# A change to a kernel

A Trainium2 kernel in Tile for eight cores. Each change is traced through the code before it is run; then its result is given, and at the end why.

## The inputs

From the reference program:

~~~python
kernel_name = 'mk_adj_resnorm_d2_adj_r2_fa58e3'
~~~

The reference program's inputs, by name, type and shape, before any split over the cores:

~~~text
x: bfloat16 [128, 128, 128]
adj: bfloat16 [128, 128]
L0_gnn_Wg0: bfloat16 [128, 128]
L0_gnn_bg0: bfloat16 [128]
L0_gnn_Wg1: bfloat16 [128, 128]
L0_gnn_bg1: bfloat16 [128]
L0_gnn_Wih: bfloat16 [4, 512, 128]
L0_gnn_Whh: bfloat16 [4, 512, 128]
L0_gnn_bih: bfloat16 [4, 512]
L0_gnn_bhh: bfloat16 [4, 512]
L1_gnn_W1: bfloat16 [256, 128]
L1_gnn_b1: bfloat16 [256]
L1_gnn_g1: bfloat16 [256]
L1_gnn_be1: bfloat16 [256]
L1_gnn_W2: bfloat16 [128, 256]
L1_gnn_b2: bfloat16 [128]
L1_gnn_g2: bfloat16 [128]
L1_gnn_be2: bfloat16 [128]
~~~

## The kernel

This version passes the check below.

~~~python
import contextlib
import math
import concourse.bass as bass
from concourse import mybir
from concourse.libnrt import (
    PhysicalAddress,
    get_dma_mask_from_physical,
    logical_to_physical_core_id,
)
from concourse.masks import make_identity
BF = mybir.dt.bfloat16
F32 = mybir.dt.float32
I32 = mybir.dt.int32
ALU = mybir.AluOpType
ACTF = mybir.ActivationFunctionType
ENG = mybir.EngineType
AX = mybir.AxisListType
NB = 16
T = 128
D = 128
NROW = NB * T
NTOT = 8 * NROW
EPS = 1e-5
CHUNK = (2, 3, 0, 1)
GW = 256
SKEW = 1
NOP = "nop"
PRE = "pre"
WAIT = 0
LAG = 2
def input_shard_spec():
    return {"x": (("core_a", "core_b", "hbm"), None, None)}
def _phys(logical, arm):
    return logical_to_physical_core_id(logical, arm.node_id_4, trn_type="TRN2")
def kernel(tc, ins, outs):
    nc = tc.nc
    out = outs[0]
    V, S, P, G = nc.vector, nc.scalar, nc.tensor, nc.gpsimd
    keep = tc.keep_in_program_order
    with tc.sbuf_pool(name="const", bufs=1) as cp, tc.sbuf_pool(
        name="work", bufs=4
    ) as wp:
        pools = {}
        stack = contextlib.ExitStack()
        def ptile(nm):
            return pools["a"].tile([128, 2, 512], F32, name=nm, tag="L", bufs=3)
        def ftile(nm):
            return pools["a"].tile([128, 512], F32, name=nm, tag="F", bufs=2)
        def btile(nm):
            return pools["b"].tile([128, 512], F32, name=nm, tag="B")
        def mtile(nm):
            return pools["b"].tile([128, 512], F32, name=nm, tag="M", bufs=2)
        adj = cp.tile([128, 128], BF, name="adj")
        xs = [cp.tile([128, 4, D], BF, name=f"xs{k}") for k in range(4)]
        wg = cp.tile([128, 2, 128], BF, name="wg")
        bg = cp.tile([128, 2, 128], BF, name="bg")
        wih = [cp.tile([128, 4, 128], BF, name=f"wih{p}") for p in range(4)]
        whh = [None] + [cp.tile([128, 4, 128], BF, name=f"whh{p}") for p in range(1, 4)]
        bias = cp.tile([128, 4, 4, 128], BF, name="bias")
        w1 = cp.tile([128, 2, 128], BF, name="w1")
        w2 = cp.tile([128, 2, 128], BF, name="w2")
        gb = cp.tile([1, 6, 128], BF, name="gb")
        ones = cp.tile([128, 512], BF, name="ones")
        idf = cp.tile([128, 128], F32, name="idf")
        idb = cp.tile([128, 128], BF, name="idb")
        epsc = cp.tile([128, 1], F32, name="epsc")
        mhalf = cp.tile([128, 4], F32, name="mhalf")
        warm = cp.tile([128, 1], F32, name="warm")
        x_t = ins["x"].rearrange("b t d -> t b d")
        def wload(dst, nm, p):
            keep(nc.sync.dma_start(out=dst[p][:], in_=ins[nm][p, :, :].rearrange("(q j) h -> q j h", j=4)))
        nc.sync.dma_start(out=adj[:], in_=ins["adj"][:, :])
        nc.scalar.dma_start(out=xs[0][:], in_=x_t[:, 0:4, :])
        nc.sync.dma_start(out=wg[:, 0, :], in_=ins["L0_gnn_Wg0"][:, :])
        nc.scalar.dma_start(out=xs[1][:], in_=x_t[:, 4:8, :])
        cen = cp.tile([128, 128], BF, name="cen")
        with tc.manual_schedule(engines={ENG.DVE, ENG.Pool, ENG.Activation}):
            make_identity(nc, idf[:])
            V.memset(epsc[:], EPS)
            V.memset(ones[:], 1.0)
            V.memset(bg[:], 0.0)
            V.memset(mhalf[:], -0.5)
            V.tensor_copy(idb[:], idf[:])
            G.memset(bias[:], 0.0)
            S.activation(warm[:], epsc[:], ACTF.Sigmoid)
        nc.sync.dma_start(out=bg[0:1, 0, :], in_=ins["L0_gnn_bg0"][:].unsqueeze(0))
        nc.sync.dma_start(out=wg[:, 1, :], in_=ins["L0_gnn_Wg1"][:, :])
        nc.sync.dma_start(out=bg[0:1, 1, :], in_=ins["L0_gnn_bg1"][:].unsqueeze(0))
        wload(wih, "L0_gnn_Wih", 0)
        nc.sync.dma_start(out=xs[2][:], in_=x_t[:, 8:12, :])
        keep(nc.sync.dma_start(out=xs[3][:], in_=x_t[:, 12:16, :]))
        for r, nm in ((0, "L0_gnn_bih"), (1, "L0_gnn_bhh")):
            keep(nc.sync.dma_start(
                out=bias[r : r + 1, :, :, :].rearrange("o p g h -> o (p g h)"),
                in_=ins[nm][:, :].flatten().unsqueeze(0),
            ))
        keep(nc.sync.dma_start(out=w1[:], in_=ins["L1_gnn_W1"].rearrange("(k p) d -> p k d", p=128)))
        for p in (1, 2, 3):
            wload(wih, "L0_gnn_Wih", p)
            wload(whh, "L0_gnn_Whh", p)
        nc.sync.dma_start(out=w2[:], in_=ins["L1_gnn_W2"].rearrange("o (k h) -> o k h", k=2))
        nc.sync.dma_start(out=gb[:, 0:2, :], in_=ins["L1_gnn_g1"].rearrange("(o k h) -> o k h", o=1, k=2))
        nc.sync.dma_start(out=gb[:, 2:4, :], in_=ins["L1_gnn_be1"].rearrange("(o k h) -> o k h", o=1, k=2))
        nc.sync.dma_start(out=gb[:, 4, :], in_=ins["L1_gnn_g2"][:].unsqueeze(0))
        nc.sync.dma_start(out=gb[:, 5, :], in_=ins["L1_gnn_be2"][:].unsqueeze(0))
        cen4 = cp.tile([128, 4, 128], BF, name="cen4")
        sel1 = cp.tile([32, 4], F32, name="sel1")
        sel2 = cp.tile([16, 2], F32, name="sel2")
        recv1 = cp.tile([32, 128], F32, name="recv1")
        recv2 = cp.tile([16, 128], F32, name="recv2")
        recv = cp.tile([128, 4, 7, 512], BF, name="recv")
        with tc.collective(
            replica_groups=[list(range(8))],
            shared_outs=[recv1[:], recv2[:], recv[:]],
            sems=7,
        ) as cc:
            pools["a"] = stack.enter_context(tc.psum_pool(name="psa", bufs=4))
            pw = ptile("pwarm")
            def spin(n):
                for _ in range(n):
                    keep(P.matmul(pw[:, 0, :], lhsT=ones[:, 0:128], rhs=ones[:], start=True, stop=True))
            spin(5)
            p0 = ftile("p0")
            adjT_ps = p0[:].bitcast(BF)[:, 0:128]
            keep(P.transpose(adjT_ps, adj[:], idb[:]))
            adjT = cp.tile([128, 128], BF, name="adjT")
            V.tensor_copy(adjT[:], adjT_ps)
            spin(1)
            p1 = ftile("p1")
            keep(P.matmul(p1[:, 0:128], lhsT=ones[:, 0:128], rhs=adjT[:], start=True, stop=True))
            rsum = cp.tile([128, 128], BF, name="rsum")
            bg1 = cp.tile([128, 128], F32, name="bg1")
            V.tensor_copy(rsum[:], p1[:, 0:128])
            spin(1)
            wihT = [cp.tile([128, 4, 128], BF, name=f"wihT{p}") for p in range(4)]
            whhT = [None] + [cp.tile([128, 4, 128], BF, name=f"whhT{p}") for p in range(1, 4)]
            w1T = cp.tile([128, 2, 128], BF, name="w1T")
            w2T = cp.tile([128, 2, 128], BF, name="w2T")
            def wtrans(pv, dst, src):
                for j in range(4):
                    P.transpose(pv[:, j * 128 : (j + 1) * 128], src[:, j, :], idb[:])
                pw = pv[:, 0:512].rearrange("h (j g m) -> h g m j", j=4, g=4)
                dw = dst[:].rearrange("h s (m j) -> h s m j", j=4)
                return (dw, pw)
            def wcopy(dw, pw):
                V.tensor_scalar(dw[:, 0], pw[:, 2], 2.0, None, ALU.mult)
                V.tensor_copy(dw[:, 1], pw[:, 3])
                V.tensor_copy(dw[:, 2:4], pw[:, 0:2])
            def busy(t, n):
                for _ in range(n):
                    keep(P.matmul(t[:, :], lhsT=idb[:], rhs=ones[:], start=True, stop=True))
            hT = [cp.tile([128, 4, T], BF, name=f"hT{k}") for k in range(4)]
            xc = [cp.tile([128, 4, D], BF, name=f"xc{k}") for k in range(4)]
            x1 = [cp.tile([128, 4, D], BF, name=f"x1_{k}") for k in range(4)]
            z = [cp.tile([128, 2, 512], BF, name=f"z{k}") for k in range(4)]
            bst1 = cp.tile([128, 2, 4, 6], F32, name="bst1")
            ahT = cp.tile([128, 128], BF, name="ahT")
            aff = cp.tile([128, 6], F32, name="aff")
            rsq = 1.0 / math.sqrt(128.0)
            def lstm_step(st, k, p, j, bs):
                nb = len(bs)
                nw = T // p
                N = nb * nw
                win = hT[k][:, bs[0] : bs[0] + nb, 0 : nw * p].rearrange("h b (i p) -> h b i p", p=p)
                src = win[:, :, :, j]
                ns = 3 if j == 0 else 4
                if j == 0:
                    yield PRE
                ps = ptile("pl").rearrange("p a b -> p (a b)")
                def gate(s):
                    return ps[:, s * GW : s * GW + N]
                for s in range(ns):
                    P.matmul(gate(s), lhsT=wihT[p - 1][:, s, :], rhs=src, start=(s % 2 == 0), stop=False)
                    P.matmul(
                        gate(s), lhsT=bias[:, p - 1, CHUNK[s], :], rhs=ones[:, 0:N],
                        start=False, stop=(j == 0 and s in (1, 2)),
                    )
                if j > 0:
                    yield PRE
                    for s in range(4):
                        P.matmul(
                            gate(s), lhsT=whhT[p - 1][:, s, :], rhs=st["h"][:, 0:N], start=False, stop=(s % 2 == 1)
                        )
                gt = wp.tile([128, 4, GW], BF, name="gt", bufs=6)
                pv = ps.rearrange("p (s n) -> p s n", s=4)
                S.activation(gt[:, 0:ns, 0:N], pv[:, 0:ns, 0:N], ACTF.Sigmoid)
                def finish():
                    c = wp.tile([128, GW], BF, name="c", bufs=8)
                    if j == 0:
                        V.scalar_tensor_tensor(c[:, 0:N], gt[:, 0, 0:N], 0.5, gt[:, 2, 0:N], ALU.subtract, ALU.mult)
                    else:
                        t1 = wp.tile([128, GW], BF, name="t1")
                        t2 = wp.tile([128, GW], BF, name="t2")
                        V.tensor_tensor(t1[:, 0:N], gt[:, 3, 0:N], st["c"][:, 0:N], ALU.mult)
                        V.scalar_tensor_tensor(t2[:, 0:N], gt[:, 0, 0:N], 0.5, gt[:, 2, 0:N], ALU.subtract, ALU.mult)
                        V.tensor_tensor(c[:, 0:N], t1[:, 0:N], t2[:, 0:N], ALU.add)
                    th = wp.tile([128, GW], BF, name="th")
                    S.activation(th[:, 0:N], c[:, 0:N], ACTF.Tanh, scale=2.0)
                    if j == p - 1:
                        V.tensor_tensor(
                            src, gt[:, 1, 0:N].rearrange("p (b i) -> p b i", b=nb),
                            th[:, 0:N].rearrange("p (b i) -> p b i", b=nb), ALU.mult,
                        )
                    else:
                        h = wp.tile([128, GW], BF, name="h", bufs=8)
                        V.tensor_tensor(h[:, 0:N], gt[:, 1, 0:N], th[:, 0:N], ALU.mult)
                        st["h"] = h
                    st["c"] = c
                yield finish
            def front(k, h):
                fb = [128, 2, 128]
                ps = ftile("pu")
                for i in range(2):
                    P.matmul(
                        ps[:, i * 128 : (i + 1) * 128], lhsT=xs[k][:, 2 * h + i, :], rhs=adjT[:],
                        start=(i == 0), stop=(i == 1),
                    )
                uT = wp.tile([128, 256], BF, name="uT")
                if h == 0:
                    yield lambda: V.tensor_copy(uT[:], ps[:, 0:256])
                else:
                    yield lambda: S.activation(uT[:], ps[:, 0:256], ACTF.Copy)
                ps2 = ptile("ph")
                P.matmul(ps2[:, 0, 0:256], lhsT=bg[:, 0, :], rhs=rsum[:].unsqueeze(1).to_broadcast(fb), start=True, stop=False)
                P.matmul(ps2[:, 0, 0:256], lhsT=wg[:, 0, :], rhs=uT[:], start=False, stop=True)
                h0 = wp.tile([128, 256], BF, name="h0")
                yield lambda: S.activation(h0[:], ps2[:, 0, 0:256], ACTF.Relu)
                if k == 0 and h == 0:
                    pb1 = ftile("pb1")
                    P.matmul(pb1[:, 0:128], lhsT=ones[:, 0:128], rhs=bg[:, 1, :], start=True, stop=True)
                    V.tensor_copy(bg1[:], pb1[:, 0:128])
                ps3 = ftile("pv")
                for i in range(2):
                    sl = slice(i * 128, (i + 1) * 128)
                    P.matmul(ps3[:, sl], lhsT=h0[:, sl], rhs=wg[:, 1, :], start=(i == 0), stop=(i == 1))
                vv = wp.tile([128, 256], BF, name="vv")
                yield lambda: V.tensor_tensor(
                    vv[:].rearrange("p (b h) -> p b h", b=2), ps3[:, 0:256].rearrange("p (b h) -> p b h", b=2),
                    bg1[:].unsqueeze(1).to_broadcast(fb), ALU.add,
                )
                ps4 = ptile("pf4")
                for i in range(2):
                    sl = slice(i * 128, (i + 1) * 128)
                    P.matmul(ps4[:, 0, sl], lhsT=vv[:, sl], rhs=adjT[:], start=(i == 0), stop=(i == 1))
                hv = hT[k][:, 2 * h : 2 * h + 2, :].rearrange("p b t -> p (b t)")
                yield lambda: S.activation(hv, ps4[:, 0, 0:256], ACTF.Relu)
            late = []
            def stream(k):
                fb = [128, 4, 128]
                halves = [front(k, h) for h in range(2)]
                for _ in range(4):
                    for f in halves:
                        yield next(f)
                for h in range(2):
                    yield from lstm_step({}, k, 1, 0, (2 * h, 2 * h + 1))
                for p in (2, 3, 4):
                    if p == 3:
                        xm = wp.tile([128, 4], F32, name="xm")
                        tr = wp.tile([128, 4, 64], F32, name="tr")
                        G.tensor_tensor(tr[:], xs[k][:, :, 0:64], xs[k][:, :, 64:128], ALU.add)
                        for n in (32, 16, 8, 4, 2):
                            G.tensor_tensor(tr[:, :, 0:n], tr[:, :, 0:n], tr[:, :, n : 2 * n], ALU.add)
                        G.tensor_tensor(xm[:].unsqueeze(2), tr[:, :, 0:1], tr[:, :, 1:2], ALU.add)
                        G.tensor_scalar(xm[:], xm[:], 1.0 / 128, None, ALU.mult)
                        G.tensor_tensor(xc[k][:], xs[k][:], xm[:].unsqueeze(2).to_broadcast([128, 4, D]), ALU.subtract)
                    st = {}
                    for j in range(p):
                        yield from lstm_step(st, k, p, j, (0, 1, 2, 3))
                for _ in range(WAIT):
                    yield NOP
                last = ptile("py3") if k == 3 else None
                py = last[:, 0, :] if k == 3 else ftile("py")[:]
                P.matmul(py[:, :], lhsT=idb[:], rhs=xc[k][:], start=True, stop=False)
                for i in range(4):
                    P.matmul(py[:, i * 128 : (i + 1) * 128], lhsT=hT[k][:, i, :], rhs=cen[:], start=False, stop=(i == 3))
                ms = wp.tile([128, 4], F32, name="ms")
                rms = wp.tile([128, 4], F32, name="rms")
                def sumsq():
                    for i in range(4):
                        sl = slice(i * 128, (i + 1) * 128)
                        jk = wp.tile([128, 128], BF, name="jk")
                        S.activation(jk[:], py[:, sl], ACTF.Square, scale=rsq, accum_out=ms[:, i : i + 1])
                    G.tensor_scalar(ms[:], ms[:], EPS, None, ALU.add)
                    G.tensor_tensor(rms[:], ms[:], mhalf[:], ALU.pow)
                yield sumsq
                if k < 3:
                    yield NOP
                if k == 3:
                    while pend:
                        pend.pop(0)[1]()
                keep(V.tensor_tensor(
                    x1[k][:], py[:, :].rearrange("p (b d) -> p b d", b=4),
                    rms[:].unsqueeze(2).to_broadcast(fb), ALU.mult,
                ))
                if k == 3:
                    late.pop(0)()
                    late.pop(0)()
                pa = last[:, 1, :] if k == 3 else ftile("pa")[:]
                for i in range(4):
                    P.matmul(pa[:, i * 128 : (i + 1) * 128], lhsT=x1[k][:, i, :], rhs=ahT[:], start=True, stop=True)
                ag = wp.tile([128, 512], BF, name="ag")
                yield lambda: keep(S.activation(ag[:], pa[:, :], ACTF.Copy))
                if k == 2:
                    pz = [ftile("pz2")[:] for _ in range(2)]
                else:
                    pz2 = ptile("pz")
                    pz = [pz2[:, q, :] for q in range(2)]
                for q in range(2):
                    P.matmul(pz[q], lhsT=w1T[:, q, :], rhs=ag[:], start=True, stop=True)
                def zcopy():
                    if k == 2:
                        for q in range(2):
                            keep(S.activation(z[k][:, q, :], pz[q], ACTF.Copy))
                    else:
                        keep(S.activation(z[k][:], pz2[:], ACTF.Copy))
                def stats(q):
                    ins = V.bn_stats(bst1[:, q, k, :], pz[q])
                    if (k, q) != (1, 0):
                        keep(ins)
                def zout():
                    stats(0)
                    if k == 1:
                        late.insert(0, lambda: stats(1))
                    else:
                        stats(1)
                    late.append(zcopy)
                    if k == 3:
                        while late:
                            late.pop(0)()
                        keep(S.activation(warm[:], epsc[:], ACTF.Sqrt))
                yield zout
            def weights():
                ps = ftile("pw0")
                a0 = wtrans(ps[:].bitcast(BF), wihT[0], wih[0])
                def fin0():
                    S.activation(a0[0][:, 0], a0[1][:, 2], ACTF.Copy, scale=2.0)
                    S.activation(a0[0][:, 1], a0[1][:, 3], ACTF.Copy)
                    S.activation(a0[0][:, 2:4], a0[1][:, 0:2], ACTF.Copy)
                yield fin0
                keep(V.tensor_scalar(bias[0:2, :, 2, :], bias[0:2, :, 2, :], 2.0, None, ALU.mult))
                for _ in range(3):
                    yield NOP
                for p in (1, 2, 3):
                    for dst, src in ((wihT, wih), (whhT, whh)):
                        ps = ftile("pw")
                        a = wtrans(ps[:].bitcast(BF), dst[p], src[p])
                        yield lambda a=a: wcopy(*a)
                ps = ftile("pw")
                pb = ps[:].bitcast(BF)
                for n, wt in enumerate((w1[:, 0, :], w1[:, 1, :], w2[:, 0, :], w2[:, 1, :])):
                    P.transpose(pb[:, n * 128 : (n + 1) * 128], wt, idb[:])
                def fin():
                    V.tensor_copy(w1T[:].rearrange("p a b -> p (a b)"), pb[:, 0:256])
                    V.tensor_copy(w2T[:].rearrange("p a b -> p (a b)"), pb[:, 256:512])
                yield fin
                keep(V.tensor_scalar(cen[:], idf[:], -1.0 / 128, None, ALU.add))
                for j in range(4):
                    G.tensor_copy(cen4[:, j, :], cen[:])
                for sel, n in ((sel1, 4), (sel2, 2)):
                    keep(V.tensor_reduce(sel[:], idf[0 : 8 * n, 0 : 8 * n].rearrange("p (r n) -> p n r", n=n), AX.X, ALU.add))
                    V.tensor_scalar(sel[:], sel[:], 0.125, None, ALU.mult)
                rs = cp.tile([128, 4], F32, name="rs")
                junk = cp.tile([128, 128], F32, name="junk")
                adi = cp.tile([128, 128], F32, name="adi")
                dg = cp.tile([128, 128], F32, name="dg")
                keep(V.tensor_reduce(rs[:, 0:1], adj[:], AX.X, ALU.add))
                keep(V.tensor_reduce(rs[:, 1:2], adjT[:], AX.X, ALU.add))
                keep(V.tensor_tensor(junk[:], adj[:], idf[:], ALU.mult))
                V.tensor_reduce(rs[:, 2:3], junk[:], AX.X, ALU.add)
                V.tensor_tensor(rs[:, 0:1], rs[:, 0:1], rs[:, 1:2], ALU.add)
                V.tensor_tensor(rs[:, 0:1], rs[:, 0:1], rs[:, 2:3], ALU.subtract)
                G.tensor_tensor(adi[:], adj[:], idf[:], ALU.add)
                dinv = rs[:, 3:4]
                G.tensor_scalar(rs[:, 0:1], rs[:, 0:1], 1.0, None, ALU.add)
                G.tensor_tensor(dinv, rs[:, 0:1], mhalf[:, 0:1], ALU.pow)
                yield lambda: V.tensor_scalar(dg[:], idf[:], dinv, None, ALU.mult)
                p2 = ftile("p2")
                P.matmul(p2[:, 0:128], lhsT=adi[:], rhs=dg[:], start=True, stop=True)
                for n in range(6):
                    P.matmul(p2[:, 128 + n : 129 + n], lhsT=gb[:, n, :], rhs=ones[0:1, 0:1], start=True, stop=True)
                def fin2():
                    V.tensor_scalar(ahT[:], p2[:, 0:128], dinv, None, ALU.mult)
                    V.tensor_copy(aff[:], p2[:, 128:134])
                yield fin2
            gens = [stream(k) for k in range(4)] + [weights()]
            start = [SKEW * k for k in range(4)] + [3]
            live = [True] * 5
            pend = []
            rnd = 0
            with contextlib.nullcontext():
                cur = [None] * 5
                def flush(k):
                    while any(q == k for q, _ in pend):
                        pend.pop(0)[1]()
                def ahead(k):
                    if live[k] and cur[k] is None:
                        flush(k)
                        cur[k] = next(gens[k], False)
                        live[k] = cur[k] is not False
                while any(live):
                    turn = [k for k in range(5) if live[k] and rnd >= start[k]]
                    for n, k in enumerate(turn):
                        ahead(k)
                        ahead(turn[(n + 1) % len(turn)])
                        if not live[k]:
                            continue
                        fb = next(gens[k]) if cur[k] == PRE else cur[k]
                        cur[k] = None
                        if fb != NOP:
                            pend.append((k, fb))
                        while len(pend) > LAG:
                            pend.pop(0)[1]()
                    rnd += 1
                while pend:
                    pend.pop(0)[1]()
            mv1 = cp.tile([128, 2, 2], F32, name="mv1")
            for q in range(2):
                V.bn_aggr(mv1[:, q, :], bst1[:, q, :, :])
            for q in range(2):
                V.scalar_tensor_tensor(
                    mv1[:, q, 1:2], mv1[:, q, 0:1], mv1[:, q, 0:1], mv1[:, q, 1:2], ALU.mult, ALU.add
                )
            pg = ftile("pg")
            P.matmul(pg[0:4, 0:128], lhsT=mv1[:].rearrange("p a b -> p (a b)"), rhs=idf[:], start=True, stop=True)
            st1 = cp.tile([4, 128], F32, name="st1")
            V.tensor_copy(st1[:], pg[0:4, 0:128])
            n1 = cc.remote_dma_broadcast_einops(recv1[:], st1[:], remote_sem=cc.sems[5], repeat="R p f -> S (R p) f")
            stack.close()
            pools["b"] = stack.enter_context(tc.psum_pool(name="psb", bufs=6))
            x1T = [cp.tile([128, 512], BF, name=f"x1T{k}") for k in range(4)]
            def turn(k):
                pt = btile("pt")
                pv = pt[:].bitcast(BF)
                for i in range(4):
                    keep(P.transpose(pv[:, i * 128 : (i + 1) * 128], x1[k][:, i, :], idb[:]))
                return pv[:, 0:512]
            S.activation(x1T[0][:], turn(0), ACTF.Copy)
            V.tensor_copy(x1T[1][:], turn(1))
            def deviation(mean, ex2, n, nm):
                nm2 = cp.tile([128, n], F32, name=nm + "a")
                std = cp.tile([128, n], F32, name=nm + "c")
                for q in range(n):
                    V.tensor_scalar(nm2[:, q : q + 1], mean[:, q : q + 1], mean[:, q : q + 1], -1.0, ALU.mult, ALU.mult)
                for q in range(n):
                    V.tensor_scalar(std[:, q : q + 1], ex2[:, q : q + 1], nm2[:, q : q + 1], 0.0, ALU.add, ALU.max)
                S.activation(std[:], std[:], ACTF.Sqrt, bias=epsc[:])
                V.reciprocal(std[:], std[:])
                return std
            cc.wait_inc(cc.sems[5], n1, acquire=[recv1[:]])
            pr = mtile("pr")
            px = mtile("px")
            P.matmul(pr[:, 0:4], lhsT=recv1[:], rhs=sel1[:], start=True, stop=True)
            x1Tp = [turn(2), turn(3)]
            busy(px, 4)
            mean1, ex1 = (pr[:, 0:4].rearrange("p (q a) -> p a q", a=2)[:, i, :] for i in range(2))
            rstd1 = deviation(mean1, ex1, 2, "bn1")
            m1 = cp.tile([128, 2], F32, name="m1")
            nm1 = cp.tile([128, 1], F32, name="nm1")
            V.tensor_copy(m1[:], mean1)
            V.tensor_scalar(nm1[:], mean1[:, 0:1], -1.0, None, ALU.mult)
            sc1 = cp.tile([128, 2], F32, name="sc1")
            sh1 = cp.tile([128, 1], F32, name="sh1")
            ns1 = cp.tile([128, 1], F32, name="ns1")
            V.tensor_tensor(sc1[:], aff[:, 0:2], rstd1[:], ALU.mult)
            V.scalar_tensor_tensor(sh1[:], nm1[:], sc1[:, 0:1], aff[:, 2:3], ALU.mult, ALU.add)
            V.scalar_tensor_tensor(ns1[:], m1[:, 1:2], sc1[:, 1:2], aff[:, 3:4], ALU.mult, ALU.subtract)
            po = [btile(f"po{k}") for k in range(4)]
            bst = cp.tile([128, 4, 6], F32, name="bst")
            for k in range(4):
                r0 = wp.tile([128, 512], BF, name="r0")
                r1 = wp.tile([128, 512], BF, name="r1")
                S.activation(r0[:], z[k][:, 0, :], ACTF.Relu, bias=sh1[:], scale=sc1[:, 0:1])
                V.tensor_scalar(r1[:], z[k][:, 1, :], sc1[:, 1:2], ns1[:], ALU.mult, ALU.max)
                pk = po[k][:]
                keep(P.matmul(pk, lhsT=w2T[:, 1, :], rhs=r1[:], start=True, stop=False))
                keep(P.matmul(pk, lhsT=w2T[:, 0, :], rhs=r0[:], start=False, stop=True))
                V.bn_stats(bst[:, k, :], pk)
            for k in (2, 3):
                S.activation(x1T[k][:], x1Tp[k - 2], ACTF.Copy)
            busy(pr, 4)
            mv = cp.tile([128, 2], F32, name="mv")
            V.bn_aggr(mv[:], bst[:])
            V.scalar_tensor_tensor(mv[:, 1:2], mv[:, 0:1], mv[:, 0:1], mv[:, 1:2], ALU.mult, ALU.add)
            P.matmul(px[0:2, 0:128], lhsT=mv[:], rhs=idf[:], start=True, stop=True)
            st2 = cp.tile([2, 128], F32, name="st2")
            V.tensor_copy(st2[:], px[0:2, 0:128])
            n2 = cc.remote_dma_broadcast_einops(recv2[:], st2[:], remote_sem=cc.sems[6], repeat="R p f -> S (R p) f")
            nml = cp.tile([128, 1], F32, name="nml")
            V.tensor_scalar(nml[:], mv[:, 0:1], -1.0, None, ALU.mult)
            oc = [cp.tile([128, 512], BF, name=f"oc{k}") for k in range(4)]
            for k in range(4):
                pk = po[k][:]
                if k // 2:
                    V.tensor_scalar(oc[k][:], pk, nml[:], None, ALU.add)
                else:
                    S.activation(oc[k][:], pk, ACTF.Identity, bias=nml[:])
            x1v = [t[:].rearrange("p (q j) -> p j q", j=4) for t in x1T]
            ocv = [t[:].rearrange("p (q j) -> p j q", j=4) for t in oc]
            pieces = [(0, 0, 2), (0, 2, 2), (1, 0, 4), (2, 0, 4), (3, 0, 4)]
            pys = []
            be2 = cp.tile([128, 128], BF, name="be2")
            G.tensor_scalar(be2[:], ones[:, 0:128], aff[:, 5:6], None, ALU.mult)
            def open_piece(n):
                k, j0, nj = pieces[n]
                pb = btile("pyo")[:]
                pys.append(pb)
                for j in range(nj):
                    keep(P.matmul(pb[:, j * 128 : (j + 1) * 128], lhsT=x1v[k][:, j0 + j, :], rhs=idb[:], start=(j == 0), stop=False))
                keep(P.matmul(
                    pb[:, 0 : nj * 128], lhsT=be2[:], rhs=cen4[:, 0:nj, :].rearrange("p a b -> p (a b)"),
                    start=False, stop=False,
                ))
            for n in range(3):
                open_piece(n)
            cc.wait_inc(cc.sems[6], n2, acquire=[recv2[:]])
            keep(P.matmul(px[:, 256:258], lhsT=recv2[:], rhs=sel2[:], start=True, stop=True))
            for n in (3, 4):
                open_piece(n)
            mean2 = px[:, 256:257]
            rstd2 = deviation(mean2, px[:, 257:258], 1, "bn2")
            dm = cp.tile([128, 1], F32, name="dm")
            dmat = cp.tile([128, 128], BF, name="dmat")
            sh2 = cp.tile([128, 128], BF, name="sh2")
            V.tensor_tensor(dm[:], mv[:, 0:1], mean2, ALU.subtract)
            V.tensor_scalar(sh2[:], ones[:, 0:128], dm[:], None, ALU.mult)
            V.tensor_scalar(dmat[:], cen[:], rstd2[:], aff[:, 4:5], ALU.mult, ALU.mult)
            res = [cp.tile([128, nj, 128], BF, name=f"res{n}") for n, (k, j0, nj) in enumerate(pieces)]
            for n, (k, j0, nj) in enumerate(pieces):
                pb = pys[n]
                for j in range(nj):
                    keep(P.matmul(pb[:, j * 128 : (j + 1) * 128], lhsT=ocv[k][:, j0 + j, :], rhs=dmat[:], start=False, stop=False))
                keep(P.matmul(
                    pb[:, 0 : nj * 128], lhsT=sh2[:], rhs=dmat[:].unsqueeze(1).to_broadcast([128, nj, 128]),
                    start=False, stop=True,
                ))
                ms = wp.tile([128, 4], F32, name="ms")
                rms = wp.tile([128, 4], F32, name="rms")
                for j in range(nj):
                    jk = wp.tile([128, 128], BF, name="jk")
                    S.activation(jk[:], pb[:, j * 128 : (j + 1) * 128], ACTF.Square, scale=rsq, accum_out=ms[:, j : j + 1])
                S.activation(rms[:, 0:nj], ms[:, 0:nj], ACTF.Sqrt, bias=epsc[:])
                V.reciprocal(rms[:, 0:nj], rms[:, 0:nj])
                V.tensor_tensor(
                    res[n][:], pb[:, 0 : nj * 128].rearrange("p (b d) -> p b d", b=nj),
                    rms[:, 0:nj].unsqueeze(2).to_broadcast([128, nj, 128]), ALU.mult,
                )
            of = out[:, :, :].flatten().rearrange("(r k q e) -> k q r e", r=8, k=4, q=128)
            def cols(n):
                _, j0, nj = pieces[n]
                return slice(j0 * 128, (j0 + nj) * 128)
            def ospan(n):
                return of[pieces[n][0], :, :, cols(n)]
            def rspan(n):
                return recv[:, pieces[n][0], :, cols(n)]
            for arm in tc.SwitchCoreId([ENG.Pool, ENG.SP], n=256):
                rank = arm.logical % 8
                first = arm.logical - rank
                if rank == 0:
                    cc.wait_entry_barrier(synchronizes=[])
                    inc = sum(
                        bin(get_dma_mask_from_physical(_phys(first + q, arm), arm.pa.phys)).count("1")
                        for q in range(1, 8)
                    )
                    def own(n):
                        nc.sync.dma_start(out=ospan(n)[:, 0, :], in_=res[n][:].rearrange("p a b -> p (a b)"))
                    for n in range(3):
                        own(n)
                    for n in range(5):
                        cc.wait_inc(cc.sems[n], inc, acquire=[rspan(n)])
                        nc.sync.dma_start(out=ospan(n)[:, 1:8, :], in_=rspan(n))
                        if n < 2:
                            own(3 + n)
                else:
                    root = _phys(first, arm)
                    pa = PhysicalAddress.from_phys(root)
                    mask = get_dma_mask_from_physical(arm.pa.phys, root)
                    for n in range(5):
                        cc.remote_dma(
                            rspan(n)[:, rank - 1, :], res[n][:].rearrange("p a b -> p (a b)"),
                            remote_sem=cc.sems[n], pid=pa.pnc, routing_id=pa.rid, dma_engine_mask=mask,
                        )
        stack.close()
~~~

## The check

Each version is built for the chip and then run in the instruction-level simulator with its race detector on. The run must end, and the outputs must be finite and agree with the reference within bounds. A version can fail by a data race, a semaphore race, a deadlock, NaN or inf, wrong values, a read of memory that it has not written, or a refusal by the build. The simulator fills memory that was never written with NaN and refuses most reads of bytes that still belong to an earlier tile. Tile gives a tile its slot at its first write; tiles of one tag take their slots in the order in which the code first writes them, while other ready work may be reordered; a deadlock over slots is found when the kernel is built. The race detector takes semaphore waits and drains, with what follows from them, as order. Queue order serves between TensorE's matmuls and transposes, except in the row-tile case below; on another engine it does not order a compute instruction's write after an earlier compute instruction's read, whatever the distance. It also counts as data races, when nothing orders them, two engines on one PSUM bank and 32-partition quadrant, reads included; two matmuls from different row tiles of one tiling mode into one bank and quadrant; and two Pool instructions in which different Q7 cores both read or both write the same 16 partitions, the cores being counted from each operand's start partition. A wait on an engine's compute instruction covers its earlier compute instructions. Most reads of SBUF or PSUM bytes last written under another tensor's name are refused, padding included.

## Change 1, to the kernel above

~~~diff
--- before.py
+++ after.py
@@ -338,7 +338,7 @@
                     S.activation(a0[0][:, 2:4], a0[1][:, 0:2], ACTF.Copy)
                 yield fin0
                 keep(V.tensor_scalar(bias[0:2, :, 2, :], bias[0:2, :, 2, :], 2.0, None, ALU.mult))
-                for _ in range(3):
+                for _ in range(5):
                     yield NOP
                 for p in (1, 2, 3):
                     for dst, src in ((wihT, wih), (whhT, whh)):
~~~

### Trace

1. The diff has one hunk. In `weights()`, `for _ in range(3): yield NOP` becomes `range(5)`. No tile, tag, bank, semaphore or shape changes. Everything the generator emits after `fin0` and the bias scaling moves two of its turns later: the copies into `wihT[1..3]` and `whhT[1..3]`, then `w1T`, `w2T`, `cen`, `ahT`, `aff`.

2. Rounds of stream 0. `start[0]` is 0, and each round takes one item from each live generator, with a `PRE` and its following `finish` counting as one item. The fronts give 2 halves x 4 yields = 8 items, in rounds 0 to 7. The two `lstm_step({}, k, 1, 0, ...)` calls take rounds 8 and 9. Then p=2 takes round 10 (j=0) and round 11 (j=1), p=3 takes rounds 12 to 14, and p=4 takes rounds 15 to 18.

3. Rounds of the weights generator. `start` gives it 3, so `fin0` is the item of round 3.
   Before: NOPs in rounds 4, 5, 6; wihT1 in 7, whhT1 in 8, wihT2 in 9, whhT2 in 10, wihT3 in 11, whhT3 in 12.
   After: NOPs in rounds 4 to 8; wihT1 in 9, whhT1 in 10, wihT2 in 11, whhT2 in 12, wihT3 in 13, whhT3 in 14, `fin` in 15, `dg` in 16, `fin2` in 17.

4. Is the copy for wihT1, yielded in round 9, emitted before the reads of round 10? It is `yield lambda a=a: wcopy(*a)`, so it goes through `pend` and is held back while `len(pend) <= LAG`, with LAG = 2. In round 9 the streams append 0, 1, 2, 3, leaving `pend` = [2, 3]. At n=4, `ahead(turn[0])` calls `flush(0)`, which finds no entry of stream 0, and advances stream 0 to its `PRE`. For j=0 that `PRE` comes before any matmul. Appending 4 then makes [2, 3, 4]; one pop leaves [3, 4]. The wihT1 copy is still pending when round 9 ends.

5. Round 10, n=0. `ahead(0)` does nothing because `cur[0]` is set. `ahead(1)` runs `flush(1)`, and no entry of stream 1 is in [3, 4]. Stream 1 is then at its second p=1 half and stops at `PRE`. Next, `next(gens[k]) if cur[k] == PRE` resumes stream 0, which emits `P.matmul(gate(s), lhsT=wihT[p - 1][:, s, :], ...)` for s = 0, 1, 2 with p = 2. Those matmuls read `wihT[1]`.

6. Does anything write `wihT[1]` earlier? It is a `cp.tile` of its own name, and its only writer is `wcopy`, through `dst[:].rearrange(...)`. That callback is popped only at n=1 of round 10: appending 0 pops 3, and appending 1 pops 4. The writes therefore follow the reads in the code. A dependency tracker can order the later copy after the matmul, but has no earlier writer on which the matmul could wait.

7. Did the version before have this gap? There wihT1 is yielded in round 7 and popped in round 8, two rounds ahead of the read; whhT1 is popped in round 9 for round 11. The old margin was three rounds from yield to use and is now one, less than the pending lag needs at the boundary between the last and first turns.

8. Other places. whhT1 (yielded 10, read 11), wihT2 (11, read 12) and whhT2 (12, read 13) repeat the fault for stream 0. wihT3 (13, read 15) and whhT3 (14, read 16) are popped in time. Stream 1 reads wihT1 in round 11, after the pop. `cen`, `ahT` and `w1T` are used only after round 18, so `fin2` in round 17 still comes early enough.

9. Weighing. The fault is fixed by the Python emission order, so no schedule avoids it: stream 0's p=2 step uses `wihT[1]` before any write to it. The forecast is a read of memory never written, met either as an unallocated tile at its first use or as unwritten bytes in the simulator. NaN carried onward through the sigmoid is the second possibility, and a refusal or deadlock over the slotless tile at build is the third.

Verdict before the run: it reads memory that it has not written, or goes out of bounds (chance of passing: 3 in 100).

### Result

The version read memory that it had not written, or went out of bounds.

~~~text
concourse.bass_interp.WorkerFailure: Worker process crashed during simulation: 1 (exit code 1), 2 (exit code 1), 3 (exit code 1), 4 (exit code 1), 5 (exit code 1), 6 (exit code 1), 7 (exit code 1), 8 (exit code 1)
Worker 1 raised RuntimeError: Attempt to read data for sbuf tensor wihT1_193 (id: 41) accessed memory that's uninitialized
(The other workers' errors are in this exception's `raised`, and on stderr.)
~~~

## Trying a fix

Steps 4 to 6 found this: `wihT1_193` is `wihT[1]`, read in round 10 while its copy sits in `pend`. Step 8 names `whhT[1]`, `wihT[2]` and `whhT[2]`. The repair must issue pending weight copies before a stream resumes from `PRE`, keeping all five NOPs.

~~~diff
--- before.py
+++ after.py
@@ -405,4 +405,6 @@
                         if not live[k]:
                             continue
+                        if cur[k] == PRE:
+                            flush(4)
                         fb = next(gens[k]) if cur[k] == PRE else cur[k]
                         cur[k] = None
~~~

At turn 0 of rounds 10 to 13, `flush(4)` issues the copy yielded one round earlier, after the older entry of stream 3. The first read of each of the four weight tiles then follows its write. `pend` keeps its order, and PSUM readers only come earlier, so a slot deadlock is unlikely. A later weight arriving late would be the hidden second fault, but the `wihT[3]`, `cen` and `ahT` rounds leave room. Chance of passing: 91 in 100.

The patched version passed the check.

The run confirms that the copies now precede their first readers, with all five NOPs kept. It was not run on a chip. The patch cures the fault but gives up part of the `LAG` deferral: older `pend` entries go early too, also in rounds 14 to 18, where no weight read needs it. Calling `wcopy(*a)` in `weights()` before each yield is another place to mend; that was not run.

## Why change 1 failed

The rule here is that a read must stand in the code after the write by its own core that it needs. Tile derives its waits from accesses in program order, so a matmul emitted before the only writer of its weights has nothing to wait for. This comes from the emission order in the code and from the refusal of uninitialized memory. Before the change, three rounds between yield and use absorbed the delay of `LAG = 2`.

A chip would be harmed too: the matmul would multiply by leftover SBUF bytes. That harm is read from the code, not run.

The trace in hindsight. The forecast was right, by the true cause. Steps 4 to 6 decided it, and recounting gives the same rounds.

Step 8 has one false phrase: "used only after round 18". The `py` matmuls that read `cen` are emitted by `ahead(0)` in the last turn of round 18. `cen` is written in round 16, so the conclusion stands.

The message settles step 9's doubt between refusal at build, NaN and an unwritten read. The later faults of step 8 (`whhT1`, `wihT2`, `whhT2`) were not reached in the failing run. The patched version has none of them: these are still yielded in rounds 10, 11 and 12, but `flush(4)` pops each at turn 0 of the next round, before the reads of rounds 11, 12 and 13.

To carry over. When a change delays a generator in an interleaved emission loop with deferred callbacks, count the turn at which each deferred copy is popped, not yielded, against the turn that emits its first reader.
